# A change to a kernel

A Trainium2 kernel in raw Bass. Each change is traced through the code before it is run; then its result is given, and at the end why.

## The inputs

From the reference program:

~~~python
kernel_name = 'mk_metaformer_d2_conv_nchw512_r4_e0ccdc'
~~~

The reference program's inputs, by name, type and shape:

~~~text
x: float32 [16, 128, 24, 24]
L0_conv_codebook: float32 [1024]
L0_conv_bias: float32 [128]
L0_ffn_Wg: float32 [128, 8]
L0_ffn_W1: float32 [8, 128, 512]
L0_ffn_W2: float32 [8, 512, 128]
L1_conv_bias: float32 [128]
L1_conv_up_filter: float32 [12]
L1_conv_down_filter: float32 [12]
L1_ffn_router_w: float32 [128, 8]
L1_ffn_w1: float32 [8, 128, 256]
L1_ffn_w2: float32 [8, 256, 128]
L1_ffn_w3: float32 [8, 128, 256]
~~~

## The kernel

This version passes the check below. Parts that the changes do not touch are left out, as marked.

~~~python
from contextlib import ExitStack, contextmanager
import numpy as np
import concourse.bass as bass
from concourse import mybir
F32 = mybir.dt.float32
F32R = mybir.dt.float32r
BF16 = mybir.dt.bfloat16
I32 = mybir.dt.int32
U32 = mybir.dt.uint32
ALU = mybir.AluOpType
ACT = mybir.ActivationFunctionType
AX = mybir.AxisListType
P = 128
IMAGES, SIDE = 16, 24
PIXELS = SIDE * SIDE
TOKENS = IMAGES * PIXELS
TILES = TOKENS // P
EXPERTS = 8
FF = 512
BLOCKS = 2 * TILES + EXPERTS
TABLE = BLOCKS + 8
REGION = TOKENS + P
SPARE = TABLE - 2 * TILES
# ... lines 24 to 35 stand in the diff
IG = 4
IMAGE_GROUPS = IMAGES // IG
GROUPS = IMAGE_GROUPS * QT
NC = IG * P
CHOICES = 2 * IG
ANSWERS = GROUPS * TPX * CHOICES
FIR = 12
UP = 58
PAIRS = UP // 2
PPX = 2 * UP
# ... lines 46 to 57 left out
def pixels(q):
    return (ROWS if q < QT - 1 else SIDE - ROWS * (QT - 1)) * SIDE
# ... lines 60 to 62 left out
def need(eng, sem, value, beat=None):
    if isinstance(value, int) and value <= 0:
        return
    eng.wait_ge(sem, value)
    if beat is not None:
        eng.sem_inc(beat, 1)
def last_user(n, ring, turn):
    return n - ring if n >= ring else max(m for m in range(turn) if m % ring == n) - turn
def groups(eng, step, between=None):
    for q in range(QT):
        step(0, q)
    if between is not None:
        between()
    with eng.Fori(1, IMAGE_GROUPS) as ig:
        for q in range(QT):
            step(ig, q)
def before(ig, q):
    if q:
        return ig, q - 1
    return None if isinstance(ig, int) and ig == 0 else (ig - 1, QT - 1)
class Chain:
    def __init__(self, eng, sem, base=0):
        self.eng, self.sem, self.base, self.n = eng, sem, base, 0
    def after(self, ins, beat=None):
# ... lines 87 to 268 stand in the diff
        self.x = sb("x", [P, GROUPS, IG, P])
        self.ident = sb("ident", [P, P])
        self.before = sb("before", [P, P], BF16)
        self.ones = sb("ones", [P, P], BF16)
        self.blank = sb("blank", [P, EXPERTS, PAY])
        self.iota8 = sb("iota8", [P, CHOICES, EXPERTS])
        self.region = sb("region", [P, IG * EXPERTS])
        self.block_no = sb("block_no", [1, TABLE])
        self.dest = sb("dest", [P, GROUPS, CHOICES], I32)
        self.wg = sb("wg", [P, 2, EXPERTS])
        self.table = sb("table", [1, 2, TABLE], I32)
        self.gh = sb("gh", [P, N_UP * PPX], F32R)
        self.gl = sb("gl", [P, N_UP * PPX], F32R)
        self.down = sb("down", [P, N_DOWN * TPX])
class ExpertWeights:
    def __init__(self, nc, ctx, layer):
        sb = lambda n, d=F32: ctx.enter_context(nc.sbuf_tensor(f"{n}_{layer}", [P, EXPERTS * FF], d))
        self.w1h, self.w1l, self.w2 = sb("w1h", F32R), sb("w1l", F32R), sb("w2")
        self.w1f = self.w1l[:].bitcast(F32)
def weights_load(wt, eng, io, layer, w_in):
    k2 = FF // P if layer == 0 else FF // P // 2
    eng.dma_start(wt.w1f, io[f"w1_{layer}"].rearrange("p e f -> p (e f)")).then_inc(w_in, 16)
    eng.dma_start(wt.w2[:].rearrange("p (e k) -> p e k", e=EXPERTS)[:, :, 0:k2 * P],
                  io[f"w2_{layer}"].rearrange("p e c d -> p e (c d)")).then_inc(w_in, 16)
class Norm:
    def __init__(self, nc, ctx, sem, name, eps):
        sb = lambda n, s: ctx.enter_context(nc.sbuf_tensor(f"{name}_{n}", s, F32))
        self.nc, self.eps = nc, eps
        self.stats, self.mv = sb("stats", [P, IG, 6]), sb("mv", [P, IG, 2])
        self.rstd = sb("rstd", [P, IG])
        self.chain, self.beat = sem(f"{name}_chain"), sem(f"{name}_beat")
        self.var_ready, self.std_ready, self.applied = (sem(f"{name}_{n}") for n in ("var", "std", "applied"))
def norm_measure(m, dve, ig, q, x):
    nc, px, g = m.nc, pixels(q), QT * ig + q
    ch = Chain(dve, m.chain, NORM_STEPS * g)
    for t in range(IG):
        ins = nc.vector.bn_stats(m.stats[0:px, t, :], x[:, t, :])
    ch.after(ins, m.beat)
    for t in range(IG):
        ins = nc.vector.bn_aggr(m.mv[0:px, t, :], m.stats[0:px, t, :])
    ch.after(ins)
    nc.vector.tensor_scalar(m.rstd[0:px], m.mv[0:px, :, 1], m.eps, None, ALU.add).then_inc(m.var_ready, 1)
def norm_root(m, act, ig, q):
    px = pixels(q)
    need(act, m.var_ready, QT * ig + q + 1)
    m.nc.scalar.activation(m.rstd[0:px], m.rstd[0:px], ACT.Sqrt).then_inc(m.std_ready, 1)
def norm_scale(m, dve, ig, q):
    nc, px, g = m.nc, pixels(q), QT * ig + q
    ch = Chain(dve, m.chain, NORM_STEPS * g + 2)
    need(dve, m.std_ready, g + 1)
    ch.after(nc.vector.reciprocal(m.rstd[0:px], m.rstd[0:px]))
def norm_apply(m, dve, ig, q, out, x):
    px = pixels(q)
    for t in range(IG):
        ins = m.nc.vector.tensor_scalar(out[:, t, :], x[:, t, :], m.mv[0:px, t, 0:1], m.rstd[0:px, t:t + 1],
                                           ALU.subtract, ALU.mult)
    ins.then_inc(m.applied, 1)
class Router:
    def __init__(self, nc, ctx, sem, r, layer, xs):
        sb = lambda n, s, d=F32: ctx.enter_context(nc.sbuf_tensor(f"r{layer}_{n}", s, d))
        ps = lambda n: ctx.enter_context(nc.psum_tensor(f"r{layer}_ps_{n}", [P, 512], F32))
        self.nc, self.r, self.layer, self.xs = nc, r, layer, xs
        self.norm = Norm(nc, ctx, sem, f"ln{layer}", 1e-5)
# ... lines 332 to 349 left out
            sem(f"route_{n}") for n in ("chain", "pool_beat", "xn", "turned", "xnt", "logits", "picked", "gap", "exp",
                             "rank", "slot", "counted", "tail", "tails", "cleared", "dve_beat"))
# ... lines 352 to 355 left out
    px = pixels(q)
# ... lines 357 to 365 left out
    px = pixels(q)
    need(act, ro.norm.applied, QT * ig + q + 1)
    ro.nc.scalar.activation(ro.xn[0:px, q, 1, :, 0:P], ro.xn[0:px, q, 0, :, 0:P], ACT.Copy).then_inc(ro.xn_ready, 1)
def route_turn(ro, pe, ig, q):
    px, g = pixels(q), QT * ig + q
    need(pe, ro.norm.applied, g + 1)
    need(pe, ro.xnt_ready, g)
    for t in range(IG):
        ins = ro.nc.tensor.transpose(ro.ps_t[:, t * P:t * P + px], ro.xn[0:px, q, 0, t, 0:P], ro.r.ident[0:px, 0:px])
    ins.then_inc(ro.turned, 1)
def route_copy_turned(ro, act, ig, q):
    px, g = pixels(q), QT * ig + q
# ... lines 378 to 381 left out
def route_logits(ro, pe, ig, q):
    px, g = pixels(q), QT * ig + q
    need(pe, ro.xnt_ready, g + 1)
    need(pe, ro.picked_ready, g)
    for t in range(IG):
        ins = ro.nc.tensor.matmul(ro.ps_l[0:px, t * EXPERTS:(t + 1) * EXPERTS], ro.xnt[:, t, 0:px],
                                    ro.r.wg[:, ro.layer, :], start=True, stop=True)
    ins.then_inc(ro.logits_ready, 1)
def route_pick(ro, dve, ig, q):
    nc, px, g = ro.nc, pixels(q), QT * ig + q
    ch = Chain(dve, ro.chain, (PICK_STEPS + PLACE_STEPS) * g)
    need(dve, ro.logits_ready, g + 1, ro.dve_beat)
    cols = lambda t: ro.ps_l[0:px, t * EXPERTS:(t + 1) * EXPERTS]
    for t in range(IG):
        ins = nc.vector.max(ro.top[0:px, t, :], cols(t))
    ch.after(ins, ro.dve_beat)
    for t in range(IG):
        ins = nc.vector.max_index(ro.top_at[0:px, t, :], ro.top[0:px, t, :], cols(t))
# ... lines 400 to 409 left out
    px, g = pixels(q), QT * ig + q
# ... lines 411 to 413 left out
    nc, px, g = ro.nc, pixels(q), QT * ig + q
# ... lines 415 to 422 left out
def route_place(ro, dve, ig, q):
    nc, px, g = ro.nc, pixels(q), QT * ig + q
    ch = Chain(dve, ro.chain, (PICK_STEPS + PLACE_STEPS) * g + PICK_STEPS)
# ... lines 426 to 438 left out
    dve.sem_inc(ro.slot_ready, 1)
def route_scatter(ro, pool, ig, q):
    px, g = pixels(q), QT * ig + q
# ... lines 442 to 448 left out
def route_count_all(ro, pe):
    pe.wait_ge(ro.chain, (PICK_STEPS + PLACE_STEPS) * GROUPS)
    ro.nc.tensor.matmul(ro.ps_rank[:, 0:EXPERTS], ro.r.ones[:], ro.earlier[:], start=True, stop=True
                          ).then_inc(ro.counted, 1)
def route_make_table(ro, dve):
    nc, r = ro.nc, ro.r
    ch = Chain(dve, ro.chain, (PICK_STEPS + PLACE_STEPS) * GROUPS)
    dve.wait_ge(ro.counted, 1)
    ch.after(nc.vector.tensor_copy(ro.count[:], ro.ps_rank[:, 0:EXPERTS]))
    nc.vector.tensor_tensor(ro.tail_i[:], ro.count[0:1], r.region[0:1, 0:EXPERTS], ALU.add).then_inc(ro.tail_ready, 1)
# ... lines 459 to 465 left out
    block_no = r.block_no[:].unsqueeze(2).to_broadcast([1, TABLE, EXPERTS])
# ... lines 467 to 477 left out
    while shift < 8:
        n -= shift
        ch.after(nc.vector.scalar_tensor_tensor(t_e[:, 0:n], t_e[:, shift:shift + n], float(EXPERTS ** shift), t_e[:, 0:n],
                                                ALU.mult, ALU.add))
        shift *= 2
    nc.vector.tensor_copy(r.table[:, 1, 0:n], t_e[:, 0:n])
def route_store_tails(ro, sp):
    sp.wait_ge(ro.tail_ready, 1)
    for e in range(EXPERTS):
        end = sp.value_load(ro.tail_i[0:1, e:e + 1], min_val=0, max_val=EXPERTS * REGION - P)
        sp.dma_start(ro.xs[bass.ds(end, P), :], ro.r.blank[:, e, :]).then_inc(ro.tails, 16)
    sp.wait_ge(ro.tails, 16 * EXPERTS)
# ... lines 490 to 533 stand in the diff
                if last:
                    route_exponent(ro, act, *last)
                route_copy_rows(ro, act, ig, q)
                route_copy_turned(ro, act, ig, q)
            groups(act, step)
            route_exponent(ro, act, *LAST)
            act.wait_ge(w_in, 32)
# ... lines 541 to 557 stand in the diff
                    route_ranks(ro, pe, *last)
                route_turn(ro, pe, ig, q)
                route_logits(ro, pe, ig, q)
            groups(pe, step)
            route_ranks(ro, pe, *LAST)
# ... lines 563 to 573 stand in the diff
                norm_scale(ro.norm, dve, ig, q)
                route_normalise(ro, dve, ig, q)
                if last:
                    route_place(ro, dve, *last)
            groups(dve, step)
            route_pick(ro, dve, *LAST)
            dve.wait_ge(factors_in, 64)
            nc.vector.scalar_tensor_tensor(fa[:], fa[:], 4.0, fb[:], ALU.mult, ALU.mult).then_inc(g_ready, 1)
# ... lines 582 to 584 left out
            dve.wait_ge(gh_ready, 1)
            nc.vector.tensor_tensor(r.gl[:], fa[:], r.gh[:].bitcast(F32), ALU.subtract)
            dve.wait_ge(w_split, 1)
            nc.vector.tensor_tensor(wt.w1l[:], wt.w1f, wt.w1h[:].bitcast(F32), ALU.subtract)
def expert_phase(nc, r, wt, layer, xs, ys):
    chunks = FF // P if layer == 0 else FF // P // 2
    HID = chunks * P
    with ExitStack() as ctx:
        sb = lambda n, s, d=F32: ctx.enter_context(nc.sbuf_tensor(f"e{layer}_{n}", s, d))
        sem = ctx.enter_context(stage_semaphores(nc, f"e{layer}_"))
        ps = lambda n: [ctx.enter_context(nc.psum_tensor(f"e{layer}_ps_{n}{i}", [P, 512], F32)) for i in range(2)]
        U, AHEAD = 8, 7
        xg = sb("xg", [P, U, PAY])
        dest, weight = sb("dest", [P, U], I32), sb("weight", [P, U])
        xh, xl = sb("xh", [P, 2, P], F32R), sb("xl", [P, 2, P], F32R)
# ... lines 600 to 602 left out
        x_in = [sem(f"x_in{s}") for s in range(U)]
        stored = [sem(f"stored{s}") for s in range(U)]
# ... lines 605 to 616 left out
        def _(sp):
            row = lambda b: sp.value_load(r.table[0:1, 0, bass.ds(b, 1)], min_val=0, max_val=EXPERTS * REGION + (SPARE - 1) * P)
            def load(b, slot, again):
                start = row(b)
                if again:
                    sp.wait_ge(x_split, b - U + 1)
                sp.dma_start(xg[:, slot, :], xs[bass.ds(start, P), :]).then_inc(x_in[slot], 16)
            for s in range(AHEAD):
                load(s, s, False)
            def step(it, s, first):
# ... lines 627 to 629 left out
            for s in range(U):
                sp.wait_ge(x_in[s], 16 * (STEPS + (1 if s < AHEAD else 0)))
        @block.gpsimd
        def _(pool):
            def step(it, s, first):
                pool.wait_ge(y_ready, U * it + s + 1)
                pool.sem_inc(pool_beat, 1)
                nc.gpsimd.indirect_dma_start(ys, bass.IndirectOffsetOnAxis(ap=dest[:, s:s + 1], axis=0),
                                             y[:, s, :], None).then_inc(stored[s], 16)
            steps(pool, step)
            for s in range(U):
                pool.wait_ge(stored[s], 16 * STEPS)
        @block.tensor
        def _(pe):
# ... lines 644 to 647 left out
            def turn_x(b, s, turn_no, early):
                pe.wait_ge(x_in[s % U], 16 * (turn_no + 1))
# ... lines 650 to 661 left out
            def turn_h(b, s, early):
# ... lines 663 to 665 left out
                for c in range(chunks):
                    ins = nc.tensor.transpose(ps_ht[s % 2][:, c * P:(c + 1) * P], h[:, s % 2, c * P:(c + 1) * P], r.ident[:])
                ins.then_inc(h_turned, 1)
            def second_product(b, s, w, early):
# ... lines 670 to 672 left out
                for c in range(chunks):
                    ins = nc.tensor.matmul(ps_y[s % 2][:, 0:P], ht[:, s % 2, c * P:(c + 1) * P],
# ... lines 675 to 685 left out
            def step(it, s, first):
# ... lines 687 to 732 left out
            def split(b, s, turn_no, early):
                dve.wait_ge(x_turned, b + 1)
                if not early:
                    dve.wait_ge(h_ready, b - 1)
                i, slot = s % 2, s % U
                if not isinstance(turn_no, int) or turn_no:
                    dve.wait_ge(stored[slot], 16 * turn_no)
                nc.vector.tensor_copy(dest[:, slot:slot + 1], xg[:, slot, DEST:DEST + 1].bitcast(I32))
                nc.vector.tensor_copy(weight[:, slot:slot + 1], xg[:, slot, WEIGHT:WEIGHT + 1])
                nc.vector.tensor_copy(xh[:, i, :], ps_x[i][:, 0:P]).then_inc(hi_done, 1)
                dve.wait_ge(hi_done, b + 1)
                nc.vector.tensor_tensor(xl[:, i, :], ps_x[i][:, 0:P], xh[:, i, :].bitcast(F32), ALU.subtract
                                        ).then_inc(x_split, 1)
# ... lines 746 to 775 left out
        self.half, self.added, self.beat = sem("half"), sem("added"), sem("add_beat")
def answers_load(an, sp, ig, q):
    px, s = pixels(q), q % an.ring
# ... lines 779 to 782 left out
    px, s, g = pixels(q), q % an.ring, QT * ig + q
# ... lines 784 to 789 left out
def conv1_phase(nc, io, r, wt, xs, ys):
    with ExitStack() as ctx:
        sb = lambda n, s, d=F32: ctx.enter_context(nc.sbuf_tensor(f"c1_{n}", s, d))
        sem = ctx.enter_context(stage_semaphores(nc, "c1_"))
        ro = Router(nc, ctx, sem, r, 1, xs)
        an = Answers(nc, ctx, sem, r, ys, 2)
        lnc = Norm(nc, ctx, sem, "lnc", 1e-6)
        R = 10
        xf = sb("xf", [P, 2, NC])
        xh, xl = sb("xh", [P, QT, NC], F32R), sb("xl", [P, QT, NC], F32R)
        a, c = sb("a", [P, 2, NC]), sb("c", [P, R, NC])
        ps_y = [ctx.enter_context(nc.psum_tensor(f"c1_py{i}", [P, 512], F32)) for i in range(2)]
        ps_z = [ctx.enter_context(nc.psum_tensor(f"c1_pz{i}", [P, 512], F32)) for i in range(3)]
# ... lines 803 to 812 left out
        after = lambda n: [s + n for s in DOWN]
# ... lines 814 to 821 left out
            def turn(it):
                for n in range(PAIRS):
                    step(it, n)
# ... lines 825 to 850 left out
            def turn(ig):
                for q in range(QT):
                    add(ig + (q + AHEAD) // QT, (q + AHEAD) % QT)
                    route_scatter(ro, pool, ig, q)
# ... lines 855 to 864 left out
        def _(pe):
# ... lines 866 to 869 left out
            def up(ig, p):
# ... lines 871 to 879 left out
                for j, (m, k, q) in enumerate(parts):
                    ins = three(ps_y[p % 2][0:PPX, :], up_w(m), k, xh[0:k, q, :], xl[0:k, q, :], j == 0, j == len(parts) - 1)
                ins.then_inc(y_raw, 1)
            def down(ig, p):
                need(pe, y_clip, PAIRS * ig + p + 1)
                t, rho = divmod(p, ROWS)
                for q, m in ((t - 1, ROWS + rho), (t, rho)):
# ... lines 887 to 891 left out
                    ins = nc.tensor.matmul(ps_z[q % 3][0:rows, :], r.down[0:PPX, m * TPX:m * TPX + rows], c[0:PPX, p % R, :],
                                           start=p == ROWS * q, stop=p == last_pair(q))
                ins.then_inc(down_done, 1)
            def step(it, n):
# ... lines 896 to 909 left out
        def _(act):
            act.wait_ge(bias_in, 32)
            for q in range(QT):
                ins = nc.scalar.activation(xh[:, q], xf[:, 0], ACT.Copy)
            ins.then_inc(bias_high, 1)
            def high_x(ig, q):
                px = pixels(q)
                need(act, lnc.applied, QT * ig + q + 1)
                need(act, y_raw, PAIRS * (ig - 1) + last_pair(q) + 1)
                nc.scalar.activation(xh[0:px, q], xf[0:px, q % 2], ACT.Copy).then_inc(xh_ready, 1)
# ... lines 920 to 923 left out
            def step(it, n):
# ... lines 925 to 942 left out
        def _(dve):
            dve.wait_ge(bias_high, 1)
            for q in range(QT):
                ins = nc.vector.tensor_tensor(xl[:, q], xf[:, 0], xh[:, q].bitcast(F32), ALU.subtract)
# ... lines 947 to 951 left out
            def normalise(ig, q):
                px = pixels(q)
                need(dve, xl_ready, QT * ig + last_user(q, 2, QT) + 1)
                if isinstance(ig, int) and ig == 0 and q < 2:
                    dve.wait_ge(bias_split, 1)
                x = r.x[0:px, bass.ds(QT * ig + q, 1)].rearrange("p a t c -> p (a t) c")
                norm_apply(lnc, dve, ig, q, xf[0:px, q % 2].rearrange("p (t c) -> p t c", c=P), x)
            def low_x(ig, q):
                px = pixels(q)
                need(dve, xh_ready, QT * ig + q + 1)
                nc.vector.tensor_tensor(xl[0:px, q], xf[0:px, q % 2], xh[0:px, q].bitcast(F32), ALU.subtract
                                        ).then_inc(xl_ready, 1)
            def leaky(ig, p):
# ... lines 965 to 967 left out
                nc.vector.scalar_tensor_tensor(c[0:PPX, p % R, :], a[0:PPX, p % 2, :], 0.2, a[0:PPX, p % 2, :],
                                               ALU.mult, ALU.max).then_inc(y_leaky, 1)
# ... lines 970 to 972 left out
            def sum_z(ig, q):
# ... lines 974 to 976 left out
                nc.vector.scalar_tensor_tensor(x, ps_z[q % 3][0:px, :], GAIN, x, ALU.mult, ALU.add).then_inc(z_added, 1)
                need(dve, z_added, g + 1, ro.norm.beat)
                norm_measure(ro.norm, dve, ig, q, r.x[0:px, bass.ds(g, 1)].rearrange("p a t c -> p (a t) c"))
            def step(it, n):
# ... lines 981 to 1000 left out
            dve.wait_ge(w_split, 1)
            nc.vector.tensor_tensor(wt.w1l[:], wt.w1f, wt.w1h[:].bitcast(F32), ALU.subtract)
def combine_phase(nc, r, ys, out):
    with ExitStack() as ctx:
        sem = ctx.enter_context(stage_semaphores(nc, "m_"))
        an = Answers(nc, ctx, sem, r, ys, QT)
        stored = sem("stored")
# ... lines 1008 to 1015 left out
        def _(act):
            def store(ig, q):
                need(act, an.added, QT * ig + q + 1)
                act.dma_start(tile_of(out, ig, q), r.x[0:pixels(q), bass.ds(QT * ig + q, 1)].rearrange("p a t c -> p (a t) c")
                              ).then_inc(stored, 16)
            groups(act, store)
            act.wait_ge(stored, 16 * GROUPS)
def host_layouts(a):
# ... lines 1024 to 1048 stand in the diff
    io["wg1"] = np.asarray(a["L1_ffn_router_w"])
    io["w1_0"] = np.asarray(a["L0_ffn_W1"]).transpose(1, 0, 2)
    io["w2_0"] = np.asarray(a["L0_ffn_W2"]).reshape(EXPERTS, 4, P, P).transpose(2, 0, 1, 3)
    io["w1_1"] = np.concatenate([np.asarray(a["L1_ffn_w1"]), np.asarray(a["L1_ffn_w3"])], 2).transpose(1, 0, 2)
    io["w2_1"] = np.asarray(a["L1_ffn_w2"]).reshape(EXPERTS, 2, P, P).transpose(2, 0, 1, 3)
    p = np.arange(P)
    io["ident"] = np.eye(P, dtype=f32)
    io["before"] = (p[:, None] < p[None, :]).astype(f32)
# ... lines 1057 to 1060 left out
    blank = np.zeros((EXPERTS + SPARE, P, PAY), np.int32)
# ... lines 1062 to 1080 left out
    pix = (np.arange(P) < PPX)[:, None]
    fa, fb = np.zeros((P, N_DOWN, TPX), f32), np.zeros((P, N_DOWN, TPX), f32)
    for m in range(N_DOWN):
        kr, kc = 2 * (m - h[None, :]) + e[:, None], j[:, None] - 2 * w[None, :]
        fa[:, m] = np.where(pix & (kr >= 0) & (kr < FIR), fd[np.clip(FIR - 1 - kr, 0, FIR - 1)], 0)
        fb[:, m] = np.where(pix & (kc >= 0) & (kc < FIR), fd[np.clip(FIR - 1 - kc, 0, FIR - 1)], 0)
    io["down_a"], io["down_b"] = fa, fb
    io["bias1"] = np.ascontiguousarray(np.broadcast_to(np.asarray(a["L1_conv_bias"]), (1, IG, P))).reshape(1, NC)
# ... lines 1089 to 1102 stand in the diff
            conv1_phase(nc, io, r, wt, xs, ys)
            expert_phase(nc, r, wt, 1, xs, ys)
        combine_phase(nc, r, ys, out)
def kernel(**inputs):
    import concourse.bacc as bacc
    from concourse.bass_utils import run_bass_kernel_spmd
    nc = bacc.Bacc("TRN2", target_bir_lowering=False, num_devices=1)
    arrays = {f"in_{k}": v for k, v in host_layouts(inputs).items()}
    io = {k[3:]: nc.dram_tensor(k, v.shape, mybir.dt.from_np(v.dtype), kind="ExternalInput").ap() for k, v in arrays.items()}
# ... lines 1112 to 1115 left out
~~~

## The check

Each version is built for the chip and then run in the instruction-level simulator with its race detector on. The run must end, and the outputs must be finite and agree with the reference within bounds. A version can fail by a data race, a semaphore race, a deadlock, NaN or inf, wrong values, a read of memory that it has not written, or a refusal by the build. The simulator fills memory that was never written with NaN and refuses most reads of bytes that still belong to an earlier tile. The race detector takes semaphore waits and drains, with what follows from them, as order. Queue order serves between TensorE's matmuls and transposes, except in the row-tile case below; on another engine it does not order a compute instruction's write after an earlier compute instruction's read, whatever the distance. It also counts as data races, when nothing orders them, two engines on one PSUM bank and 32-partition quadrant, reads included; two matmuls from different row tiles of one tiling mode into one bank and quadrant; and two Pool instructions in which different Q7 cores both read or both write the same 16 partitions, the cores being counted from each operand's start partition. A wait on an engine's compute instruction covers its earlier compute instructions. Most reads of SBUF or PSUM bytes last written under another tensor's name are refused, padding included.

## Change 1, to the kernel above

~~~diff
--- before.py
+++ after.py
@@ -24,12 +24,15 @@
 PAY = 132
 DEST, WEIGHT = P, P + 1
 NORM_STEPS, PICK_STEPS, PLACE_STEPS = 3, 6, 4
-CGS, CIN, RPAD = 4, 32, 32
+CGS, CIN = 5, 26
+CP = CGS * SIDE
+LAST_CIN = P - CIN * (CGS - 1)
+LAST_P = (CGS - 1) * SIDE
 TAPS, HALO = 7, 3
 WPAD = SIDE + 2 * HALO
-NW = IMAGES * SIDE
-KLEN = TAPS * P
-WRING = 4
+NW = SIDE * IMAGES
+KLEN = TAPS * CP
+WRING, NRING = 4, 3
 ROWS = 5
 TPX = ROWS * SIDE
 QT = 5
@@ -87,182 +90,199 @@
         ins.then_inc(self.sem, 1)
         self.n += 1
         need(self.eng, self.sem, self.base + self.n, beat)
-def conv0_phase(nc, io, x1d):
+def conv0_phase(nc, io, r, xs, x):
     with ExitStack() as ctx:
         sb = lambda n, s, d=F32: ctx.enter_context(nc.sbuf_tensor(n, s, d))
         sem = ctx.enter_context(stage_semaphores(nc, ""))
-        x = sb("c0_x", [P, NW, CIN])
-        pad = sb("c0_pad", [P, CIN, IMAGES, WPAD])
-        sq = sb("c0_sq", [P, NW, CIN])
-        part = sb("c0_part", [P, NW])
-        rstd = sb("c0_rstd", [P, NW])
+        cen = sb("c0_cen", [P, NW, CIN])
+        part, rstd = sb("c0_part", [P, NW]), sb("c0_rstd", [P, NW])
         wring = sb("c0_w", [P, WRING, KLEN])
         wh, wl = sb("c0_wh", [P, 2, KLEN], F32R), sb("c0_wl", [P, 2, KLEN], F32R)
-        ph, pl = sb("c0_ph", [P, 2, IMAGES, WPAD], F32R), sb("c0_pl", [P, 2, IMAGES, WPAD], F32R)
-        tmp = sb("c0_tmp", [P, 2, NW])
-        bias = sb("c0_bias", [P, CIN])
-        mean_w = sb("c0_meanw", [P, P])
-        check = sb("c0_check", [P, 2, NW])
-        osign = sb("c0_osign", [P, 2])
+        nrm = sb("c0_nrm", [P, NRING, IMAGE_GROUPS, WPAD, IG])
+        ph, pl = sb("c0_ph", [P, 2, IMAGE_GROUPS, WPAD, IG], F32R), sb("c0_pl", [P, 2, IMAGE_GROUPS, WPAD, IG], F32R)
+        bias, check, osign = sb("c0_bias", [P, CIN]), sb("c0_check", [P, NW]), sb("c0_osign", [P, 2])
+        mean_w, before_f = sb("c0_meanw", [P, CP]), sb("before_f", [P, P])
+        sq = r.x[:].rearrange("p g t c -> p (g t c)")[:, 0:NW * CIN].rearrange("p (n c) -> p n c", c=CIN)
         ps_stat = [ctx.enter_context(nc.psum_tensor(f"c0_ps{i}", [P, 512], F32)) for i in range(4)]
         ps = [ctx.enter_context(nc.psum_tensor(f"c0_acc{i}", [P, 512], F32)) for i in range(4)]
-        mean_w_in = sem("c0_mean_w_in")
-        consts_in, x_in = sem("c0_consts_in"), [sem(f"c0_x_in{i}") for i in range(4)]
+        mean_w_in, consts_in, route_consts, blank_in = sem("c0_mean_w_in"), sem("c0_consts_in"), sem("c0_route_consts"), sem("c0_blank_in")
+        x_in = [sem(f"c0_x_in{i}") for i in range(4)]
         w_in = [sem(f"c0_w_in{i}") for i in range(WRING)]
-        padded, sums, mean_ready, centred = sem("c0_padded"), sem("c0_sums"), sem("c0_mean"), sem("c0_centred")
-        var_summed, var_ready, std_ready = sem("c0_var_summed"), sem("c0_var_ready"), sem("c0_std_ready")
-        squared, chain, rstd_ready, normed = sem("c0_squared"), sem("c0_chain"), sem("c0_rstd_ready"), sem("c0_normed")
-        acc_ready, acc_free, x1_ready, stored = sem("c0_acc_ready"), sem("c0_acc_free"), sem("c0_x1_ready"), sem("c0_stored")
-        w_free, high_ready, split_ready, act_beat = (sem(n) for n in ("c0_w_free", "c0_high", "c0_split", "c0_act_beat"))
+        (cleared, ones_set, summed, mean_ready, centred, squared, var_summed, var_ready, var_eps, std_ready, inverted, rstd_ready,
+         before_ready) = (sem("c0_" + n) for n in ("cleared", "ones", "summed", "mean", "centred", "squared", "var_summed", "var",
+                                                   "var_eps", "std", "inverted", "rstd", "before"))
+        wh_ready, w_free, normed, ph_ready, split_ready, acc_ready, scaled, acc_free = (
+            sem("c0_" + n) for n in ("wh", "w_free", "normed", "ph", "split", "acc", "scaled", "acc_free"))
         Q = NW // 4
-        PER_STORE = 8
+        quarter = lambda q: slice(q * Q, (q + 1) * Q)
         block = ctx.enter_context(nc.Block())
-        def store(eng, cg):
-            eng.wait_ge(x1_ready, CIN)
-            for n in range(0, IMAGES, PER_STORE):
-                eng.dma_start(
-                    x1d[:, n * SIDE:(n + PER_STORE) * SIDE, cg * CIN:(cg + 1) * CIN],
-                    x[cg * RPAD:cg * RPAD + SIDE, n * SIDE:(n + PER_STORE) * SIDE, :]).then_inc(stored, 16)
-        def normalise(vector, n):
-            v = pad[:, :, n, HALO:HALO + SIDE]
-            return vector.tensor_tensor(v, v, rstd[:, n * SIDE:(n + 1) * SIDE].unsqueeze(1).to_broadcast([P, CIN, SIDE]), ALU.mult)
         @block.sync
         def _(sp):
             for q in range(4):
-                sp.dma_start(x[:, q * Q:(q + 1) * Q, :], io["xh"][:, q * Q:(q + 1) * Q, :]).then_inc(x_in[q], 16)
-            with sp.Fori(0, CIN // WRING) as it:
-                for s in range(WRING):
-                    sp.wait_ge(w_free, WRING * it + s + 1)
-                    sp.dma_start(wring[:, s, :], io["w0"][bass.ds(WRING * it + s, 1)].rearrange("a p k -> p (a k)")
-                                 ).then_inc(w_in[s], 16)
-            store(sp, 0)
-            store(sp, 1)
-            sp.wait_ge(stored, 16 * IMAGES // PER_STORE * CGS)
+                sp.dma_start(x[0:CP, quarter(q), :], io["xh"][:, quarter(q), :]).then_inc(x_in[q], 16)
+            for i in range(CIN):
+                if i >= WRING:
+                    sp.wait_ge(w_free, i - WRING + 1)
+                sp.dma_start(wring[0:CP, i % WRING, :], io["w0"][i]).then_inc(w_in[i % WRING], 16)
+            sp.wait_ge(route_consts, 16 * 9)
+            sp.wait_ge(blank_in, 16)
         @block.gpsimd
         def _(pool):
-            nc.gpsimd.memset(pad[:, :, :, 0:HALO], 0.0).then_inc(padded, 1)
-            nc.gpsimd.memset(pad[:, :, :, HALO + SIDE:], 0.0).then_inc(padded, 1)
-            for q in range(4):
-                pool.wait_ge(rstd_ready, q + 1)
-                normalise(nc.gpsimd, 4 * q + 3).then_inc(normed, 1)
+            nc.gpsimd.memset(sq[LAST_P:CP, :, LAST_CIN:CIN], 0.0).then_inc(cleared, 1)
+            pool.wait_ge(cleared, 1)
+            nc.gpsimd.memset(nrm[:, :, :, 0:HALO, :].rearrange("p s g w t -> p (s g) w t"), 0.0).then_inc(cleared, 1)
+            nc.gpsimd.memset(nrm[:, :, :, HALO + SIDE:, :].rearrange("p s g w t -> p (s g) w t"), 0.0).then_inc(cleared, 1)
+            nc.gpsimd.memset(r.ones[:], 1.0).then_inc(ones_set, 1)
+            pool.wait_ge(cleared, 3)
+            pool.wait_ge(ones_set, 1)
+            pool.wait_ge(rstd_ready, 1)
+            for i in range(CIN):
+                if i >= NRING:
+                    pool.wait_ge(split_ready, i - NRING + 1)
+                nc.gpsimd.tensor_tensor(nrm[0:CP, i % NRING, :, HALO:HALO + SIDE, :].rearrange("p g w t -> p g (w t)"),
+                                        cen[0:CP, :, i].rearrange("p (g n) -> p g n", g=IMAGE_GROUPS),
+                                        rstd[0:CP, :].rearrange("p (g n) -> p g n", g=IMAGE_GROUPS), ALU.mult).then_inc(normed, 1)
         @block.scalar
         def _(act):
-            act.dma_start(mean_w[:], io["mean_w"]).then_inc(mean_w_in, 16)
-            act.wait_ge(x_in[1], 16)
-            for dst, name in ((bias[:], "bias0"), (check[:], "check"), (osign[:], "osign")):
+            act.dma_start(mean_w[0:CP], io["mean_w"]).then_inc(mean_w_in, 16)
+            for dst, name in ((bias[0:CP], "bias0"), (check[0:CP], "check"), (osign[0:CP], "osign")):
                 act.dma_start(dst, io[name]).then_inc(consts_in, 16)
+            for dst, name in ((r.ident[:], "ident"), (before_f[:], "before"), (r.region[:], "region"),
+                              (r.wg[:, 0, :], "wg0"), (r.wg[:, 1, :], "wg1"), (r.block_no[:], "block_no"), (r.dest[:], "dest")):
+                act.dma_start(dst, io[name]).then_inc(route_consts, 16)
+            act.dma_start(r.iota8[:].rearrange("p a e -> p (a e)"), io["iota8"]).then_inc(route_consts, 16)
+            act.dma_start(r.blank[:].rearrange("p e c -> p (e c)"), io["blank"]).then_inc(route_consts, 16)
+            act.dma_start(xs[EXPERTS * REGION:, :], io["blank_rows"]).then_inc(blank_in, 16)
+            def square(q):
+                act.wait_ge(centred, q + 1)
+                nc.scalar.activation(sq[0:CP, quarter(q), 0:LAST_CIN], cen[0:CP, quarter(q), 0:LAST_CIN], ACT.Square)
+                nc.scalar.activation(sq[0:LAST_P, quarter(q), LAST_CIN:CIN], cen[0:LAST_P, quarter(q), LAST_CIN:CIN], ACT.Square
+                                     ).then_inc(squared, 1)
+            def high_w(i):
+                act.wait_ge(w_in[i % WRING], 16 * (i // WRING + 1))
+                if i >= 2:
+                    act.wait_ge(acc_ready, i - 1)
+                nc.scalar.activation(wh[0:CP, i % 2], wring[0:CP, i % WRING], ACT.Copy).then_inc(wh_ready, 1)
+            def high_x(i):
+                act.wait_ge(normed, i + 1)
+                nc.scalar.activation(ph[:, i % 2], nrm[:, i % NRING], ACT.Copy).then_inc(ph_ready, 1)
+            def scale_out(i):
+                act.wait_ge(acc_ready, i + 1)
+                acc = ps[i % 4][0:CP, 0:NW].rearrange("p (a b t) -> p a b t", b=2, t=IG)
+                for odd in range(2):
+                    ins = nc.scalar.activation(acc[:, :, odd, :], acc[:, :, odd, :], ACT.Identity, bias=bias[0:CP, i:i + 1],
+                                               scale=osign[0:CP, (i + odd) % 2:(i + odd) % 2 + 1])
+                ins.then_inc(scaled, 1)
             for q in range(4):
-                act.wait_ge(centred, q + 1)
-                src = pad[:, :, 4 * q:4 * q + 4, HALO:HALO + SIDE].rearrange("p c n w -> p n w c")
-                for k in range(4):
-                    ins = nc.scalar.activation(sq[:, q * Q + k * SIDE:q * Q + (k + 1) * SIDE, :], src[:, k], ACT.Square)
-                ins.then_inc(squared, 1)
-            for q in range(4):
-                act.wait_ge(var_ready, q + 1)
-                cols = slice(q * Q, (q + 1) * Q)
-                nc.scalar.activation(rstd[:, cols], rstd[:, cols], ACT.Sqrt).then_inc(std_ready, 1)
-            act.wait_ge(normed, 8)
-            act.wait_ge(padded, 2)
-            with act.Fori(0, CIN // WRING) as it:
-                for s in range(WRING):
-                    act.wait_ge(w_in[s], 16 * it + 16)
-                    act.sem_inc(act_beat, 1)
-                    act.wait_ge(acc_ready, WRING * it + s + 1)
-                    act.sem_inc(act_beat, 1)
-                    nc.scalar.activation(wh[:, s % 2], wring[:, s], ACT.Copy)
-                    nc.scalar.activation(ph[:, s % 2], pad[:, bass.ds(WRING * it + s, 1)].rearrange("p a n w -> p (a n) w"), ACT.Copy
-                                         ).then_inc(high_ready, 1)
-            store(act, 2)
-            store(act, 3)
+                square(q)
+            act.wait_ge(var_eps, 1)
+            nc.scalar.activation(rstd[0:CP], rstd[0:CP], ACT.Sqrt).then_inc(std_ready, 1)
+            for i in range(2):
+                high_w(i)
+            act.wait_ge(cleared, 3)
+            high_x(0)
+            act.wait_ge(consts_in, 48)
+            for i in range(CIN):
+                if i + 1 < CIN:
+                    if i + 1 >= 2:
+                        high_w(i + 1)
+                    high_x(i + 1)
+                if i:
+                    scale_out(i - 1)
+            scale_out(CIN - 1)
         @block.tensor
         def _(pe):
             pe.wait_ge(mean_w_in, 16)
             def mean(q):
-                pe.wait_ge(sums, q + 1)
-                nc.tensor.matmul(ps_stat[q][:, 0:Q], mean_w[:], part[:, q * Q:(q + 1) * Q], start=True, stop=True
+                pe.wait_ge(summed, q + 1)
+                nc.tensor.matmul(ps_stat[q][0:CP, 0:Q], mean_w[0:CP], part[0:CP, quarter(q)], start=True, stop=True
                                  ).then_inc(mean_ready, 1)
             def variance(q):
-                pe.wait_ge(squared, q + 1)
-                for c in range(CIN):
-                    ins = nc.tensor.matmul(ps_stat[q][:, 0:Q], mean_w[:], sq[:, q * Q:(q + 1) * Q, c], start=c == 0, stop=c == CIN - 1)
-                ins.then_inc(var_summed, 1)
-            mean(0)
-            mean(1)
+                pe.wait_ge(var_summed, q + 1)
+                nc.tensor.matmul(ps_stat[q][0:CP, Q:2 * Q], mean_w[0:CP], part[0:CP, quarter(q)], start=True, stop=True
+                                 ).then_inc(var_ready, 1)
             for q in range(4):
-                if q < 2:
-                    mean(q + 2)
-                variance(q)
-            pe.sem_inc(acc_ready, 2)
-            with pe.Fori(0, CIN // WRING) as it:
-                for s in range(WRING):
-                    pe.wait_ge(split_ready, WRING * it + s + 1)
-                    pe.wait_ge(acc_free, WRING * it + s + 1)
-                    h = s % 2
-                    parts = ((wl, ph), (wh, pl), (wh, ph))
-                    for n in range(3 * TAPS):
-                        kw, (w, v) = n // 3, parts[n % 3]
-                        ins = nc.tensor.matmul(ps[s][:, 0:NW], w[:, h, kw * P:(kw + 1) * P], v[:, h, :, kw:kw + SIDE],
-                                               start=n == 0, stop=n == 3 * TAPS - 1)
-                    ins.then_inc(acc_ready, 1)
+                mean(q)
+                if q >= 2:
+                    variance(q - 2)
+            variance(2)
+            variance(3)
+            for i in range(CIN):
+                h = i % 2
+                pe.wait_ge(split_ready, i + 1)
+                if i >= 4:
+                    pe.wait_ge(acc_free, i - 3)
+                parts = ((wh, ph), (wl, ph), (wh, pl))
+                for n in range(3 * TAPS):
+                    kw, (w, v) = n // 3, parts[n % 3]
+                    ins = nc.tensor.matmul(ps[i % 4][0:CP, 0:NW], w[0:CP, h, kw * CP:(kw + 1) * CP], v[0:CP, h, :, kw:kw + SIDE, :].rearrange("p g w t -> p g (w t)"),
+                                           start=n == 0, stop=n == 3 * TAPS - 1)
+                ins.then_inc(acc_ready, 1)
         @block.vector
         def _(dve):
-            dve.sem_inc(acc_free, WRING)
-            dve.sem_inc(w_free, WRING)
-            ch = Chain(dve, chain)
             def add_up(q):
-                cols = slice(q * Q, (q + 1) * Q)
                 dve.wait_ge(x_in[q], 16)
-                nc.vector.tensor_reduce(part[:, cols], x[:, cols, :], AX.X, ALU.add).then_inc(sums, 1)
+                nc.vector.tensor_reduce(part[0:CP, quarter(q)], x[0:CP, quarter(q), :], AX.X, ALU.add).then_inc(summed, 1)
             def centre(q):
                 dve.wait_ge(mean_ready, q + 1)
-                for k in range(4):
-                    c = slice(q * Q + k * SIDE, q * Q + (k + 1) * SIDE)
-                    ins = nc.vector.tensor_tensor(
-                        pad[:, :, 4 * q + k, HALO:HALO + SIDE].rearrange("p c w -> p w c"), x[:, c, :],
-                        ps_stat[q][:, k * SIDE:(k + 1) * SIDE].unsqueeze(2).to_broadcast([P, SIDE, CIN]), ALU.subtract)
-                ins.then_inc(centred, 1)
+                nc.vector.tensor_tensor(cen[0:CP, quarter(q), :], x[0:CP, quarter(q), :],
+                                        ps_stat[q][0:CP, 0:Q].unsqueeze(2).to_broadcast([CP, Q, CIN]), ALU.subtract
+                                        ).then_inc(centred, 1)
+            def sum_squares(q):
+                if q == 0:
+                    dve.wait_ge(cleared, 1)
+                dve.wait_ge(squared, q + 1)
+                nc.vector.tensor_reduce(part[0:CP, quarter(q)], sq[0:CP, quarter(q), :], AX.X, ALU.add).then_inc(var_summed, 1)
+            def add_eps(q):
+                dve.wait_ge(var_ready, q + 1)
+                return nc.vector.tensor_scalar(rstd[0:CP, quarter(q)], ps_stat[q][0:CP, Q:2 * Q], 1e-6, None, ALU.add)
+            def low_w(i):
+                dve.wait_ge(wh_ready, i + 1)
+                nc.vector.tensor_tensor(wl[0:CP, i % 2], wring[0:CP, i % WRING], wh[0:CP, i % 2].bitcast(F32), ALU.subtract
+                                        ).then_inc(w_free, 1)
+            def low_x(i):
+                dve.wait_ge(ph_ready, i + 1)
+                nc.vector.tensor_tensor(pl[:, i % 2], nrm[:, i % NRING], ph[:, i % 2].bitcast(F32), ALU.subtract
+                                        ).then_inc(split_ready, 1)
+            def add_out(i):
+                dve.wait_ge(scaled, i + 1)
+                nc.vector.tensor_tensor(x[0:CP, :, i], ps[i % 4][0:CP, 0:NW], x[0:CP, :, i], ALU.add).then_inc(acc_free, 1)
             add_up(0)
-            for q in range(4):
-                if q < 3:
-                    add_up(q + 1)
-                centre(q)
+            add_up(1)
+            centre(0)
+            add_up(2)
+            centre(1)
+            sum_squares(0)
+            add_up(3)
+            centre(2)
+            sum_squares(1)
+            centre(3)
+            sum_squares(2)
+            add_eps(0)
+            add_eps(1)
+            sum_squares(3)
+            add_eps(2)
+            add_eps(3).then_inc(var_eps, 1)
+            dve.wait_ge(route_consts, 16 * 9)
+            nc.vector.tensor_copy(r.before[:], before_f[:]).then_inc(before_ready, 1)
             dve.wait_ge(consts_in, 48)
-            for q in range(4):
-                cols = slice(q * Q, (q + 1) * Q)
-                dve.wait_ge(var_summed, q + 1)
-                nc.vector.tensor_scalar(rstd[:, cols], ps_stat[q][:, 0:Q], 1e-6, None, ALU.add).then_inc(var_ready, 1)
-                dve.wait_ge(std_ready, q + 1)
-                ch.after(nc.vector.reciprocal(rstd[:, cols], rstd[:, cols]))
-                ch.after(nc.vector.tensor_tensor(rstd[:, cols], rstd[:, cols], check[:, 0, cols], ALU.mult))
-                dve.sem_inc(rstd_ready, 1)
-                for k in range(3):
-                    ins = normalise(nc.vector, 4 * q + k)
-                ins.then_inc(normed, 1)
-            dve.wait_ge(normed, 8)
-            def split(i, s):
-                h = s % 2
-                dve.wait_ge(high_ready, i + 1)
-                nc.vector.tensor_tensor(wl[:, h], wring[:, s % WRING], wh[:, h].bitcast(F32), ALU.subtract).then_inc(w_free, 1)
-                nc.vector.tensor_tensor(pl[:, h], pad[:, bass.ds(i, 1)].rearrange("p a n w -> p (a n) w"), ph[:, h].bitcast(F32),
-                                        ALU.subtract).then_inc(split_ready, 1)
-            base = ch.n
-            def turn(it, last):
-                step = Chain(dve, chain, base + 2 * WRING * it)
-                for s in range(WRING):
-                    i = WRING * it + s
-                    if not (last and s == WRING - 1):
-                        split(i + 1, s + 1)
-                    dve.wait_ge(acc_ready, i + 3)
-                    step.after(nc.vector.scalar_tensor_tensor(tmp[:, s % 2, :], ps[s][:, 0:NW], osign[:, s % 2:s % 2 + 1],
-                                                              check[:, 1, :], ALU.mult, ALU.mult))
-                    dve.sem_inc(acc_free, 1)
-                    xr = x[:, :, bass.ds(i, 1)].rearrange("p n a -> p (n a)")
-                    step.after(nc.vector.scalar_tensor_tensor(xr, tmp[:, s % 2, :], bias[:, bass.ds(i, 1)], xr, ALU.add, ALU.add))
-                    dve.sem_inc(x1_ready, 1)
-            split(0, 0)
-            with dve.Fori(0, CIN // WRING - 1) as it:
-                turn(it, False)
-            turn(CIN // WRING - 1, True)
+            dve.wait_ge(std_ready, 1)
+            nc.vector.reciprocal(rstd[0:CP], rstd[0:CP]).then_inc(inverted, 1)
+            dve.wait_ge(inverted, 1)
+            nc.vector.tensor_tensor(rstd[0:CP], rstd[0:CP], check[0:CP], ALU.mult).then_inc(rstd_ready, 1)
+            low_w(0)
+            low_w(1)
+            low_x(0)
+            for i in range(CIN):
+                if i + 1 < CIN:
+                    if i + 1 >= 2:
+                        low_w(i + 1)
+                    low_x(i + 1)
+                if i:
+                    add_out(i - 1)
+            add_out(CIN - 1)
+            dve.wait_ge(acc_free, CIN)
+            dve.wait_ge(before_ready, 1)
 class Routing:
     def __init__(self, nc, ctx):
         sb = lambda n, s, d=F32: ctx.enter_context(nc.sbuf_tensor(n, s, d))
@@ -490,44 +510,43 @@
 def route_finish(ro, pool):
     for q in range(QT):
         pool.wait_ge(ro.scattered[q], 16 * CHOICES * IMAGE_GROUPS)
-def route0_phase(nc, io, r, wt, xs, src):
+def route0_phase(nc, io, r, wt, xs, c0_x, x1d):
     with ExitStack() as ctx:
         sem = ctx.enter_context(stage_semaphores(nc, "r0_"))
         ro = Router(nc, ctx, sem, r, 0, xs)
         fa, fb = (ctx.enter_context(nc.sbuf_tensor(n, [P, N_UP * PPX], F32)) for n in ("factor_a", "factor_b"))
-        before_f = ctx.enter_context(nc.sbuf_tensor("before_f", [P, P], F32))
         down_b = ctx.enter_context(nc.sbuf_tensor("down_b", [P, N_DOWN * TPX], F32))
         x_in = [sem(f"x_in{q}") for q in range(QT)]
-        consts_in, blank_in, init, w_in, w_split, factors_in, g_ready, gh_ready, blank_out = (
-            sem(n) for n in ("consts_in", "blank_in", "init", "w_in", "w_split", "factors_in", "g", "gh", "blank_out"))
+        x_out = [sem(f"x_out{ig}") for ig in range(IMAGE_GROUPS)]
+        w_in, w_split, factors_in, g_ready, gh_ready = (sem(n) for n in ("w_in", "w_split", "factors_in", "g", "gh"))
         block = ctx.enter_context(nc.Block())
         LAST = (IMAGE_GROUPS - 1, QT - 1)
         @block.sync
         def _(sp):
+            for ig in range(IMAGE_GROUPS):
+                sp.dma_start(x1d[ig].rearrange("p w t c -> p (w t) c"), c0_x[0:CP, ig * SIDE * IG:(ig + 1) * SIDE * IG, :]
+                             ).then_inc(x_out[ig], 16)
             def load(ig, q):
-                px = pixels(q)
-                need(sp, ro.norm.applied, QT * (ig - 1) + q + 1)
-                for row in range(px // SIDE):
-                    sp.dma_start(r.x[row * SIDE:(row + 1) * SIDE, bass.ds(QT * ig + q, 1)].rearrange("p a t c -> p (a t) c"),
-                                 src[ROWS * q + row].rearrange("(n w) c -> w n c", w=SIDE)[:, bass.ds(IG * ig, IG), :]
-                                 ).then_inc(x_in[q], 16)
+                if q == 0:
+                    sp.wait_ge(x_out[ig], 16)
+                for row in range(pixels(q) // SIDE):
+                    for cg in range(CGS):
+                        cw = CIN if cg < CGS - 1 else LAST_CIN
+                        sp.dma_start(r.x[row * SIDE:(row + 1) * SIDE, QT * ig + q, :, cg * CIN:cg * CIN + cw],
+                                     x1d[ig, cg * SIDE + ROWS * q + row, :, :, 0:cw]).then_inc(x_in[q], 16)
             def load_weights():
                 for dst, name in ((fa, "up_a"), (fb, "up_b"), (r.down, "down_a"), (down_b, "down_b")):
                     sp.dma_start(dst[:], io[name].rearrange("p m k -> p (m k)")).then_inc(factors_in, 16)
                 weights_load(wt, sp, io, 0, w_in)
-            groups(sp, load, load_weights)
-            sp.wait_ge(blank_in, 16)
+            for q in range(QT):
+                load(0, q)
+            load_weights()
+            for ig in range(1, IMAGE_GROUPS):
+                for q in range(QT):
+                    load(ig, q)
             route_store_tails(ro, sp)
         @block.scalar
         def _(act):
-            for dst, name in ((r.ident[:], "ident"), (before_f[:], "before"), (r.region[:], "region"),
-                              (r.wg[:, 0, :], "wg0"), (r.wg[:, 1, :], "wg1")):
-                act.dma_start(dst, io[name]).then_inc(consts_in, 16)
-            act.dma_start(r.iota8[:].rearrange("p a e -> p (a e)"), io["iota8"]).then_inc(consts_in, 16)
-            act.dma_start(r.block_no[:], io["block_no"]).then_inc(consts_in, 16)
-            act.dma_start(r.dest[:], io["dest"]).then_inc(consts_in, 16)
-            act.dma_start(r.blank[:].rearrange("p e c -> p (e c)"), io["blank"]).then_inc(blank_in, 16)
-            act.dma_start(xs[EXPERTS * REGION:, :], io["blank_rows"]).then_inc(blank_out, 16)
             def step(ig, q):
                 last = before(ig, q)
                 norm_root(ro.norm, act, ig, q)
@@ -541,17 +560,13 @@
             nc.scalar.activation(wt.w1h[:], wt.w1f, ACT.Copy).then_inc(w_split, 1)
             act.wait_ge(g_ready, 1)
             nc.scalar.activation(r.gh[:], fa[:], ACT.Copy).then_inc(gh_ready, 1)
-            act.wait_ge(blank_out, 16)
         @block.gpsimd
         def _(pool):
-            nc.gpsimd.memset(r.ones[:], 1.0).then_inc(init, 1)
             route_clear(ro, pool)
             groups(pool, lambda ig, q: route_scatter(ro, pool, ig, q))
             route_finish(ro, pool)
         @block.tensor
         def _(pe):
-            pe.wait_ge(consts_in, 16 * 8)
-            pe.wait_ge(init, 2)
             def step(ig, q):
                 last = before(ig, q)
                 if last:
@@ -563,11 +578,9 @@
             route_count_all(ro, pe)
         @block.vector
         def _(dve):
-            dve.wait_ge(consts_in, 16 * 8)
-            nc.vector.tensor_copy(r.before[:], before_f[:]).then_inc(init, 1)
             def step(ig, q):
                 last = before(ig, q)
-                need(dve, x_in[q], 16 * (pixels(q) // SIDE) * (ig + 1), ro.norm.beat)
+                need(dve, x_in[q], 16 * CGS * (pixels(q) // SIDE) * (ig + 1), ro.norm.beat)
                 norm_measure(ro.norm, dve, ig, q, r.x[0:pixels(q), bass.ds(QT * ig + q, 1)].rearrange("p a t c -> p (a t) c"))
                 if last:
                     route_pick(ro, dve, *last)
@@ -1024,25 +1037,28 @@
     f32 = np.float32
     x = np.asarray(a["x"])
     io = {}
-    xh = np.zeros((CGS, RPAD, IMAGES, SIDE, CIN), f32)
-    xh[:, :SIDE] = x.reshape(IMAGES, CGS, CIN, SIDE, SIDE).transpose(1, 3, 0, 4, 2)
-    io["xh"] = xh.reshape(P, NW, CIN)
+    xp = np.zeros((IMAGES, CGS * CIN, SIDE, SIDE), f32)
+    xp[:, :P] = x
+    io["xh"] = xp.reshape(IMAGE_GROUPS, IG, CGS, CIN, SIDE, SIDE).transpose(2, 4, 0, 5, 1, 3).reshape(CP, NW, CIN)
     c = np.arange(P).reshape(P, 1, 1)
     kh, kw = np.arange(TAPS).reshape(1, TAPS, 1), np.arange(TAPS).reshape(1, 1, TAPS)
     idx = (c * 1337 + kh * 7919 + kw * 2971 + 3 * 104729) % 1024
-    taps = np.asarray(a["L0_conv_codebook"])[idx].reshape(CGS, CIN, TAPS, TAPS)
-    w0 = np.zeros((CIN, CGS, RPAD, TAPS, CGS, RPAD), f32)
+    taps = np.zeros((CGS * CIN, TAPS, TAPS), f32)
+    taps[:P] = np.asarray(a["L0_conv_codebook"])[idx]
+    taps = taps.reshape(CGS, CIN, TAPS, TAPS)
+    w0 = np.zeros((CIN, CGS, SIDE, TAPS, CGS, SIDE), f32)
     for ho in range(SIDE):
         for hi in range(max(0, ho - HALO), min(SIDE, ho + HALO + 1)):
             for g in range(CGS):
                 w0[:, g, hi, :, g, ho] = taps[g, :, hi - ho + HALO, :]
-    io["w0"] = w0.reshape(CIN, P, KLEN)
-    b = np.asarray(a["L0_conv_bias"]).reshape(CGS, 1, CIN)
-    io["bias0"] = np.ascontiguousarray(np.broadcast_to(b, (CGS, RPAD, CIN))).reshape(P, CIN)
-    row = np.arange(P) % RPAD
-    io["mean_w"] = ((row[:, None] == row[None, :]) & (row < SIDE)[:, None] & (row < SIDE)[None, :]).astype(f32) / f32(P)
-    col = np.arange(NW) % SIDE
-    io["check"] = np.stack([1.0 - 2.0 * ((row[:, None] + col) % 2), 1.0 - 2.0 * (col % 2) + 0 * row[:, None]], 1).astype(f32)
+    io["w0"] = w0.reshape(CIN, CP, KLEN)
+    b = np.zeros((CGS * CIN,), f32)
+    b[:P] = np.asarray(a["L0_conv_bias"])
+    io["bias0"] = np.ascontiguousarray(np.broadcast_to(b.reshape(CGS, 1, CIN), (CGS, SIDE, CIN))).reshape(CP, CIN)
+    row = np.arange(CP) % SIDE
+    io["mean_w"] = (row[:, None] == row[None, :]).astype(f32) / f32(P)
+    col = np.arange(NW) // IG % SIDE
+    io["check"] = (1.0 - 2.0 * ((row[:, None] + col) % 2)).astype(f32)
     sgn = 1.0 - 2.0 * (row % 2)
     io["osign"] = np.stack([-sgn, sgn], 1).astype(f32)
     io["wg0"] = np.asarray(a["L0_ffn_Wg"])
@@ -1089,14 +1105,15 @@
     return {k: np.ascontiguousarray(v) for k, v in io.items()}
 def metaformer(nc, io, out):
     dram = lambda n, rows, cols: nc.dram_tensor(n, (rows, cols), F32).ap()
-    x1 = nc.dram_tensor("x1", (SIDE, NW, P), F32).ap()
+    x1 = nc.dram_tensor("x1", (IMAGE_GROUPS, CP, SIDE, IG, CIN), F32).ap()
     xs, ys = dram("routed", EXPERTS * REGION + SPARE * P, PAY), dram("answers", ANSWERS + (EXPERTS + SPARE) * P, P)
-    conv0_phase(nc, io, x1)
     with ExitStack() as ctx:
         r = Routing(nc, ctx)
         with ExitStack() as inner:
+            x = inner.enter_context(nc.sbuf_tensor("c0_x", [P, NW, CIN], F32))
+            conv0_phase(nc, io, r, xs, x)
             wt = ExpertWeights(nc, inner, 0)
-            route0_phase(nc, io, r, wt, xs, x1)
+            route0_phase(nc, io, r, wt, xs, x, x1)
             expert_phase(nc, r, wt, 0, xs, ys)
         with ExitStack() as inner:
             wt = ExpertWeights(nc, inner, 1)
~~~

### Trace

1. The hunks in order.
 - Constants: CGS=5, CIN=26, CP=120, LAST_CIN=24, LAST_P=96, NRING=3, KLEN=840.
 - `conv0_phase`: rewritten with new tiles `cen`, `nrm` and `before_f`; `sq` becomes a view of `r.x`; every loop is unrolled over 26 channels; a new set of semaphores; routing constants are loaded here.
 - `route0_phase`: `c0_x` is stored to `x1d` and then loaded per channel group; the constant loads and the `init` and `consts_in` waits go.
 - `host_layouts`: five groups of 26 channels, column order (group, w, image).
 - `metaformer`: `r` and `c0_x` are allocated ahead of conv0, and `x1` changes shape.

2. Sizes. NW=384, Q=96. `sq` needs 384·26=9984 floats; `r.x` holds 20·4·128=10240, so the view fits. Conv0's tiles and `c0_x` come to about 126 KB per partition. The Routing tiles add about 53 KB plus 928 bytes per N_UP entry, and N_UP is not printed, so the total cannot be formed. PSUM is 4+4 tiles of one bank each, which is 8 of 8.

3. Statistics. Does the variance matmul collide with `centre` in `ps_stat[q]`? Mean uses columns 0:96 and variance 96:192 of one bank. `variance(q)` waits `var_summed` q+1, reached after `sum_squares(q)`, which waits `squared` q+1, and `square(q)` waits `centred` q+1. So `centre(q)` has completed before PE writes the bank again, and `add_eps(q)` waits `var_ready` q+1. `part` is overwritten by `sum_squares(q)` only after `mean_ready` came back from PE's read. Ordered.

4. Are all bytes of `sq` written before the reduce? `square` writes [0:120, :, 0:24] and [0:96, :, 24:26]; Pool's memset writes [96:120, :, 24:26], and `dve.wait_ge(cleared, 1)` precedes the read. Start partition 96 is a quadrant start. Complete.

5. The root chain. `add_eps(3).then_inc(var_eps, 1)` covers the earlier three, ACT waits 1, DVE waits `std_ready`, then `inverted`, and `rstd_ready` reaches Pool. The tiles involved are read at 0:CP: `check`, `bias` and `osign` are loaded at 0:CP with `consts_in` 48 = 3·16. `route_consts` counts 7+1+1=9 transfers and the waits ask 16·9. Each of these agrees.

6. Main loop, weights. Trip i=0: `high_w(0)` waits `w_in[0]` 16 and writes `wh[0:CP, 0]`; `low_w(0)` waits `wh_ready` 1 and increments `w_free`. Middle i=10: `high_w(10)` waits `acc_ready` 9, so matmul 8, the last user of half 0, is done. SP at i=10 waits `w_free` 7, so slot 2's earlier user, channel 6, was read by ACT and DVE. Last i=25: `w_in[1]` needs 16·7, and slot 1 gets channels 1,5,...,25, seven loads. No overlap and no starvation.

7. Main loop, PSUM. i=4 uses bank 0 and waits `acc_free` 1, given by `add_out(0)` after `scaled` 1. ACT's `scale_out(0)` waits `acc_ready` 1. PE at i=25 waits 22. Does ACT block? In trip i ACT needs `acc_ready` i for `high_w(i+1)`, whose matmul i-1 needs `split_ready` i, from `low_x(i-1)` issued before; no cycle. The scale view (48, 2, 4) selects w parity, and 26 is even, so `(i + odd) % 2` matches the global channel parity.

8. The activation ring. Pool writes at slot i%3:
 `nc.gpsimd.tensor_tensor(nrm[0:CP, i % NRING, :, HALO:HALO + SIDE, :]...`
 and the memsets write `nrm[:, :, :, 0:HALO, :]` and `nrm[:, :, :, HALO + SIDE:, :]`. Pool at i=3 waits `split_ready` 1, so `low_x(0)` and, through `ph_ready`, ACT's read are done. Order is sound.

9. Who writes all the bytes ACT reads? The reader is
 `nc.scalar.activation(ph[:, i % 2], nrm[:, i % NRING], ACT.Copy)`,
 over 128 partitions, 4 groups, all 30 padded columns, 4 images. For partitions 0..119, halo columns 0..2 and 27..29 come from the memsets and columns 3..26 from Pool's product. For partitions 120..127 the halo comes from the memsets, which cover all P. Columns 3..26 of partitions 120..127 have no writer: the product stops at CP=120, and no other printed line writes `nrm`. At i=0 that is 8·4·24·4 = 3072 elements never written in slot 0.

10. Could something earlier have filled them? `nrm` is a tensor created in conv0, the first phase, and `Routing` and `c0_x` before it do not alias it while live. The replaced `pad` had whole-P writers; the new one does not. `low_x` repeats the read with `pl[:, i % 2], nrm[:, i % NRING]` over 128 partitions, also taking the copied NaN from `ph`.

11. Does the result get contaminated? The matmul operands are `w[0:CP...]` and `v[0:CP...]`, so partitions 120..127 of `ph` and `pl` do not enter the sums, and `add_out` writes `x[0:CP]`. The outputs would not carry that NaN. The read itself remains, and the check counts a read of memory not written as a failure.

12. Remaining places. `x_out[ig]` stores columns 96·ig to 96·(ig+1), four transfers each on its own semaphore, and `load(ig, 0)` waits 16. Each load is shape [24, 4, cw] on both sides, cw 26 or 24, sum 128. DVE waits 16·5·rows·(ig+1), which matches 5 transfers per row. Host layouts give 5·24=120 rows and pad channels 128..129 with zeros, so `cen` there is finite. `pe.wait_ge(init, 2)` is removed, but `ones` and `before` are now completed in the earlier block, with `before_ready` and `ones_set` waited there.

13. Weighing. Synchronisation, counts and layouts close. The one fault is certain on any schedule: the first `high_x(0)` reads `nrm` partitions 120..127, interior columns, which nothing writes. It occurs inside conv0, before any output. The forecast is a refused read of never-written memory; the uncertainty is whether the simulator reports it as such or as NaN on the way, or lets an unused value through.

Verdict before the run: it reads memory that it has not written, or goes out of bounds (chance of passing: 17 in 100).

### Result

The version read memory that it had not written, or went out of bounds.

~~~text
RuntimeError: Attempt to read data for sbuf tensor c0_nrm (id: 27) accessed memory that's partially uninitialized
~~~

## Trying a fix

Step 9 found this fault: the message's tensor `c0_nrm` is `nrm`, and "partially uninitialized" fits its unwritten interior on partitions 120 to 127. A repair must keep readers within `0:CP`; the matmuls need no more. `low_x`, named in step 10, needs the same bound.

~~~diff
--- before.py
+++ after.py
@@ -166,5 +166,5 @@
             def high_x(i):
                 act.wait_ge(normed, i + 1)
-                nc.scalar.activation(ph[:, i % 2], nrm[:, i % NRING], ACT.Copy).then_inc(ph_ready, 1)
+                nc.scalar.activation(ph[0:CP, i % 2], nrm[0:CP, i % NRING], ACT.Copy).then_inc(ph_ready, 1)
             def scale_out(i):
                 act.wait_ge(acc_ready, i + 1)
@@ -243,5 +243,5 @@
             def low_x(i):
                 dve.wait_ge(ph_ready, i + 1)
-                nc.vector.tensor_tensor(pl[:, i % 2], nrm[:, i % NRING], ph[:, i % 2].bitcast(F32), ALU.subtract
+                nc.vector.tensor_tensor(pl[0:CP, i % 2], nrm[0:CP, i % NRING], ph[0:CP, i % 2].bitcast(F32), ALU.subtract
                                         ).then_inc(split_ready, 1)
             def add_out(i):
~~~

Both readers now cover exactly the 120 partitions that the halo memsets and the product fill, and the matmuls read `v[0:CP, ...]` only. No semaphore, count or allocation changes. The remaining risk is a second fault that the early stop hid: a wrong value from the new layouts, or a race in the unrolled loop or in the reworked loads of `route0_phase`. The printed waits and shapes close, so a pass is likely. Chance of passing: 83 in 100.

The patched version failed with a semaphore race.

~~~text
SemaphoreRace: SP (I-1380) increments semaphore 126:r0_x_in0 from 400 to 416 and is not ordered after DVE (I-2494)'s wait for it >= 400, which can be met by SP (I-1253) (incremented it to 16), SP (I-1254) (incremented it to 32), SP (I-1255) (incremented it to 48), SP (I-1256) (incremented it to 64), SP (I-1257) (incremented it to 80), SP (I-1258) (incremented it to 96), SP (I-1259) (incremented it to 112), SP (I-1260) (incremented it to 128), SP (I-1261) (incremented it to 144), SP (I-1262) (incremented it to 160), SP (I-1263) (incremented it to 176), SP (I-1264) (incremented it to 192), SP (I-1265) (incremented it to 208), SP (I-1266) (incremented it to 224), SP (I-1267) (incremented it to 240), SP (I-1268) (incremented it to 256), SP (I-1269) (incremented it to 272), SP (I-1270) (incremented it to 288), SP (I-1271) (incremented it to 304), SP (I-1272) (incremented it to 320), SP (I-1273) (incremented it to 336), SP (I-1274) (incremented it to 352), SP (I-1275) (incremented it to 368), SP (I-1276) (incremented it to 384), SP (I-1277) (incremented it to 400) and also by SP (I-1254) (
~~~

### A second try, on top of the first

The first fault is gone; a second that it hid now shows, outside the first patch. In `load`, each row issues 5 transfers, and `q` 0 has 5 rows, so SP (I-1253) to (I-1277) are 25 increments that bring `r0_x_in0` to 400. DVE's wait at `ig` 0 asks 16·5·5 = 400. SP (I-1380), from 400 to 416, is the first transfer of `load(1, 0)`. Change 1 deleted `need(sp, ro.norm.applied, QT * (ig - 1) + q + 1)`, since when SP waits only `x_out[1]`, which orders the increment after neither that wait nor the 25 completions. The message is cut after a second reference to (I-1254). A repair must order each reuse of `x_in[q]` after DVE's previous wait. DVE indexes `ig` in a loop, so restoring the wait is smaller than separate semaphores; inside `load` it covers every `q` and `ig`.

~~~diff
--- before.py
+++ after.py
@@ -528,4 +528,5 @@
                              ).then_inc(x_out[ig], 16)
             def load(ig, q):
+                need(sp, ro.norm.applied, QT * (ig - 1) + q + 1)
                 if q == 0:
                     sp.wait_ge(x_out[ig], 16)
~~~

For `ig` 0 the value is at most 0 and `need` adds nothing. From `ig` 1 on, `applied` for the previous group at the same `q` follows DVE's wait on `x_in[q]`, so the new increments are ordered. That normalisation needs only rows already requested, and the weights are issued before any such wait, so no cycle appears. A later fault, in layouts or in the tables' moved constants, could still be hidden. Chance of passing: 84 in 100.

The patched version passed the check.

The first run confirms that the `c0_nrm` refusal is gone, the second that the whole passes; neither hunk of the first patch was tested alone, and the patched version was not run on a chip. The patch cures both faults, but gives up loads that run further ahead of normalisation. The second try also rests on the left-out body of `route_normalise`, which is taken to raise `applied` once per tile.

- "A repair must keep readers within `0:CP`": clearing the interior rows would also serve.
- "The printed waits and shapes close": the `x_in` wait did not.
- "must order each reuse": after the counted increments also serves.

## Why change 1 failed

By the check, every byte that these ACT and DVE operands read needs a writer. Before the change `centre` filled the interior of `pad` on all 128 partitions.

An increment that a wait did not count, but that could fill its count in place of a counted one, must follow the wait or the increments it counted; the deleted `applied` wait gave that order.

On a chip only the checker objects to the first fault, by the code: rows 120..127 of `ph` and `pl` enter no sum and reach no output (not run).

The trace in hindsight. Step 9 decided the first fault, and its count of 3072 holds. The first result settles step 13's doubt whether an unused value would be let through.

Step 13 is false where it says "Synchronisation, counts and layouts close" and speaks of "The one fault": the run of the first try shows the unordered reuse of `x_in[q]`. Step 12 checked only the total, not which transfers could supply it. By the Trainium skill's DMA page, when two DMAs in flight share a semaphore, the later one's engine completions can fill the count before the earlier one has landed, so DVE could measure rows not yet there (not run on a chip). The patched version orders group 1's loads after the earlier normalisation and passes.

Step 2's 53 KB rested on the left-out N_DOWN.

To carry over. When a change narrows a tile's producer to fewer partitions, compare each reader's partition range with every writer's, column by column, since halo memsets over all partitions do not cover the interior. When it deletes a wait, ask which semaphore's reuse that wait ordered, even where the data slots are distinct.
